# A change to a kernel

A Trainium2 kernel in Tile for eight cores. Each change is traced through the code before it is run; then its result is given, and at the end why.

## The inputs

From the reference program:

~~~python
kernel_name = 'mk_prb_d2_jaxref_r4_8b3d3a'
~~~

The reference program's inputs, by name, type and shape, before any split over the cores:

~~~text
L0_attn_x: bfloat16 [8, 1024, 256]
L0_attn_Wq: bfloat16 [256, 256]
L0_attn_Wk: bfloat16 [256, 256]
L0_attn_Wv: bfloat16 [256, 256]
L0_attn_Wo: bfloat16 [256, 256]
L0_ffn_W_gate: bfloat16 [256, 8]
L0_ffn_b_gate: bfloat16 [8]
L0_ffn_W1: bfloat16 [8, 256, 256]
L0_ffn_b1: bfloat16 [8, 256]
L0_ffn_W2: bfloat16 [8, 256, 256]
L0_ffn_b2: bfloat16 [8, 256]
L1_attn_Wq: bfloat16 [256, 256]
L1_attn_Wk: bfloat16 [256, 256]
L1_attn_Wv: bfloat16 [256, 256]
L1_attn_Wo: bfloat16 [256, 256]
L1_attn_bo: bfloat16 [256]
L1_ffn_We: bfloat16 [8, 256, 256]
L1_ffn_be: bfloat16 [8, 256]
L1_ffn_Wg: bfloat16 [256, 8]
L1_ffn_bg: bfloat16 [8]
~~~

## The kernel

This version passes the check below.

~~~python
from concourse import mybir, bass
AF = mybir.ActivationFunctionType
ALU = mybir.AluOpType
bf = mybir.dt.bfloat16
f32 = mybir.dt.float32
u32 = mybir.dt.uint32
SUM_MIN, SUM_MAX = 1e-8, 1e8
def input_shard_spec():
    return {"L0_attn_x": (("core_a", "core_b", "hbm"), None, None)}
class K:
    def __init__(self, tc, ins, out):
        self.tc, self.nc, self.ins, self.out = tc, tc.nc, ins, out
    def consts(self):
        nc, cp = self.nc, self.cp
        ident = self.ident = cp.tile([128, 128], bf, name="ident")
        nc.gpsimd.memset(ident[:], 1.0)
        nc.gpsimd.affine_select(ident[:], ident[:], pattern=[[-1, 128]], compare_op=ALU.is_equal, fill=0.0, base=0, channel_multiplier=1)
        par = cp.tile([128, 4], f32, name="par")
        self.half = cp.tile([128, 2], f32, name="half")
        nc.gpsimd.memset(par[:], 1.0)
        nc.gpsimd.affine_select(par[:], par[:], pattern=[[-32, 4]], compare_op=ALU.is_ge, fill=0.0, base=0, channel_multiplier=1)
        nc.gpsimd.affine_select(par[:], par[:], pattern=[[32, 4]], compare_op=ALU.is_ge, fill=0.0, base=15, channel_multiplier=-1)
        nc.vector.reduce_sum(self.half[:, 0:1], par[:], axis=mybir.AxisListType.X)
        nc.vector.tensor_scalar(self.half[:, 1:2], self.half[:, 0:1], -1.0, 1.0, op0=ALU.mult, op1=ALU.add)
        self.mhalf = cp.tile([128, 4], f32, name="mhalf")
        nc.gpsimd.memset(self.mhalf[:], -0.5)
        self.iota = cp.tile([128, 8], f32, name="iota")
        self.V, self.Vp = [], []
        for l in range(2):
            self.Vp.append(cp.tile([128, 8, 288], bf, name=f"V{l}"))
            self.V.append(self.Vp[l][:, :, 0:272].rearrange("p t (h d) -> p t h d", d=17))
        nc.gpsimd.memset(self.V[0][:, :, :, 16:17], 1.0)
        nc.gpsimd.memset(self.Vp[0][:, :, 272:288], 0.0)
        self.wpad = []
        for l in range(2):
            w = cp.tile([128, 4, 128], bf, name=f"wpad{l}")
            self.wpad.append(w)
    def load(self):
        nc, cp, ins = self.nc, self.cp, self.ins
        self.x = []
        xv = ins["L0_attn_x"][0].rearrange("(i p) d -> p i d", p=128)
        for g in range(2):
            self.x.append(cp.tile([128, 4, 256], bf, name=f"x{g}"))
        stage = self.ep.tile([128, 25, 256], bf, name="stage", tag="ev")
        self.raw = {}
        def attn_w(l, i, n, eng):
            t = stage[:, 8 * l + 2 * i:8 * l + 2 * i + 2, :]
            eng.dma_start(out=t, in_=ins[f"L{l}_attn_{n}"][:, :].rearrange("(a p) m -> p a m", p=128))
            self.raw[n, l] = t
        nc.sync.dma_start(out=self.x[0][:, 0:2, :], in_=xv[:, 0:2, :])
        attn_w(0, 0, "Wq", nc.scalar)
        attn_w(0, 1, "Wk", nc.sync)
        nc.scalar.dma_start(out=self.x[0][:, 2:4, :], in_=xv[:, 2:4, :])
        attn_w(0, 2, "Wv", nc.sync)
        attn_w(0, 3, "Wo", nc.scalar)
        for i, n in enumerate(("Wq", "Wk", "Wv", "Wo")):
            attn_w(1, i, n, nc.sync)
        self.Wg, self.bg = [], []
        self.brow = []
        for l in range(2):
            self.Wg.append(cp.tile([128, 2, 8], bf, name=f"Wg{l}"))
            self.bg.append(cp.tile([128, 8], bf, name=f"bg{l}"))
            self.brow.append(cp.tile([128, 256], bf, name=f"brow{l}"))
        self.b1 = cp.tile([128, 8, 2], bf, name="b1")
        self.b2 = cp.tile([8, 256], bf, name="b2")
        self.W1 = cp.tile([128, 8, 2, 256], bf, name="W1")
        self.W2 = cp.tile([128, 8, 2, 256], bf, name="W2")
        self.We = cp.tile([128, 8, 2, 256], bf, name="We")
        self.bflat = stage[:].rearrange("p s m -> p (s m)")[:, 4096:4096 + 2056]
        self.bpad = stage[:, 16:24, :].rearrange("p e (a c) -> p e a c", c=128)
        def gate_w(l, wn, bn):
            nc.sync.dma_start(out=self.Wg[l][:], in_=ins[wn][:, :].rearrange("(a p) e -> p a e", p=128))
            nc.sync.dma_start(out=self.bg[l][:], in_=ins[bn][:].partition_broadcast(128))
        def big(t, n):
            v = ins[n][:, :, :].rearrange("e (a p) h -> p e a h", p=128)
            for q in range(4):
                nc.sync.dma_start(out=t[:, 2 * q:2 * q + 2], in_=v[:, 2 * q:2 * q + 2])
        gate_w(0, "L0_ffn_W_gate", "L0_ffn_b_gate")
        nc.sync.dma_start(out=self.b1[:], in_=ins["L0_ffn_b1"][:, :].rearrange("e (a p) -> p e a", p=128))
        nc.sync.dma_start(out=self.x[1][:], in_=xv[:, 4:8, :])
        big(self.W2, "L0_ffn_W2")
        nc.sync.dma_start(out=self.b2[:], in_=ins["L0_ffn_b2"][:, :])
        big(self.W1, "L0_ffn_W1")
        gate_w(1, "L1_ffn_Wg", "L1_ffn_bg")
        big(self.We, "L1_ffn_We")
    def idle_consts(self):
        nc = self.nc
        for e in range(8):
            nc.gpsimd.memset(self.iota[:, e:e + 1], float(e))
        for l in range(2):
            nc.gpsimd.memset(self.wpad[l][:], 0.0)
            nc.gpsimd.memset(self.wpad[l][:, :, 8:9], 1.0)
            nc.gpsimd.memset(self.brow[l][:], 0.0)
        nc.gpsimd.memset(self.V[1][:, :, :, 16:17], 1.0)
        nc.gpsimd.memset(self.Vp[1][:, :, 272:288], 0.0)
        nc.gpsimd.memset(self.bflat, 0.0)
    def late_consts(self):
        nc = self.nc
        while self.slot < 1:
            yield None
        diag = self.bflat.rearrange("p (e x) -> p e x", x=257)[:, :, 0:129:128]
        nc.gpsimd.tensor_copy(diag, self.b1[:])
        self.nb1 = self.cp.tile([128, 8, 2], f32, name="nb1")
        nc.vector.tensor_scalar(self.nb1[:], self.b1[:], -1.0, None, op0=ALU.mult)
        nc.sync.dma_start(out=self.brow[1][0:8, :], in_=self.ins["L1_ffn_be"][:, :])
        nc.sync.dma_start(out=self.brow[1][8:9, :], in_=self.ins["L1_attn_bo"][:].unsqueeze(0))
        self.late = True
    def gtile(self, shape, dt, name):
        return self.gp.tile(shape, dt, name=name, tag="g")
    def transpose_weights(self, l, names):
        nc = self.nc
        ps = self.sp1.tile([128, 2, 2, 256], bf, name="wT_ps", tag="Sl")
        for j, n in enumerate(names):
            raw = self.raw[n, l]
            for mb in range(2):
                for nb in range(2):
                    nc.tensor.transpose(ps[:, j, mb, nb * 128:(nb + 1) * 128], raw[:, nb, mb * 128:(mb + 1) * 128], self.ident[:])
        for j, n in enumerate(names):
            t = self.cp.tile([128, 2, 256], bf, name=f"{n}T{l}")
            nc.scalar.copy(t[:], ps[:, j])
            self.WT[n, l] = t
    def bias_prep(self):
        nc = self.nc
        while self.slot < 2 or not self.late:
            yield None
        bp = self.bpad
        ps = self.gtile([128, 256], f32, "b2ps")
        for e in range(8):
            for hb in range(2):
                nc.tensor.matmul(ps[:], bp[:, e, hb, :], self.W2[:, e, hb, :], start=(e + hb == 0), stop=(e == 7 and hb == 1))
            if e in (1, 3, 5):
                yield 0.53, 0.0
        nc.vector.tensor_tensor(self.brow[0][0:8, :], ps[0:8, :], self.b2[:], op=ALU.add)
        yield 0.53, 0.35
    def ln_proj(self, l, h):
        nc = self.nc
        g, o = h // 2, 2 * (h % 2)
        first = l == 0 and h == 0
        while l == 1 and (0, h) not in self.fdone or l == 0 and h > 1 and self.slot < (0, 0, 3, 5)[h]:
            yield None
        src = self.x[g] if l == 0 else self.r[0, g]
        st = self.sp.tile([128, 2, 6], f32, name="st")
        mv = self.sp.tile([128, 2, 2], f32, name="mv")
        ve = self.sp.tile([128, 2], f32, name="ve")
        rs = self.sp.tile([128, 2], f32, name="rs")
        xn = self.wp.tile([128, 2, 256], bf, name="xn")
        for i in range(2):
            nc.vector.bn_stats(st[:, i, :], src[:, o + i, :])
        for i in range(2):
            nc.vector.bn_aggr(mv[:, i, :], st[:, i, :])
        nc.vector.tensor_scalar(ve[:], mv[:, :, 1], 1e-5, None, op0=ALU.add)
        nc.gpsimd.tensor_tensor(rs[:], ve[:], self.mhalf[:, 0:2], op=ALU.pow)
        yield 0.0, 0.95
        yield from self.after(1)
        for i in range(2):
            nc.vector.tensor_scalar(xn[:, i, :], src[:, o + i, :], mv[:, i, 0:1], rs[:, i:i + 1], op0=ALU.subtract, op1=ALU.mult)
        yield 0.0, 0.52
        yield from self.after(1)
        ps = self.gtile([128, 2, 256], bf, "xT_ps")
        for i in range(2):
            for c in range(2):
                nc.tensor.transpose(ps[:, c, i * 128:(i + 1) * 128], xn[:, i, c * 128:(c + 1) * 128], self.ident[:])
        if h % 2 == 0:
            self.xT[l, g] = self.xp.tile([128, 2, 512], bf, name="xT")
        xT = self.xT[l, g][:, :, o * 128:(o + 2) * 128]
        nc.vector.tensor_copy(xT, ps[:])
        self.xdone.add((l, h))
        yield 0.27, 0.35
        yield from self.after(1)
        for f in range(2):
            fs = slice(f * 128, (f + 1) * 128)
            pqk = self.gtile([128, 2, 256], f32, "pqk")
            for j, n in enumerate(("Wq", "Wk")):
                for mb in range(2):
                    nc.tensor.matmul(pqk[:, j, :], self.WT[n, l][:, mb, fs], xT[:, mb, :], start=(mb == 0), stop=(mb == 1))
            q = self.qp.tile([128, 2, 256], bf, name="q")
            k = self.kp.tile([128, 256], bf, name="k")
            if first and f == 0:
                nc.vector.tensor_scalar(q[:, 0, :], pqk[:, 0, :], self.half[:, 0:1], None, op0=ALU.mult)
                nc.scalar.activation(q[:, 1, :], pqk[:, 0, :], AF.Copy, scale=self.half[:, 1:2])
            else:
                nc.vector.tensor_tensor(q[:], pqk[:, 0, :].unsqueeze(1).to_broadcast([128, 2, 256]), self.half[:].unsqueeze(2).to_broadcast([128, 2, 256]), op=ALU.mult)
            nc.vector.tensor_copy(k[:], pqk[:, 1, :])
            self.Q[l, h, f], self.Kt[l, h, f] = q, k
            yield 0.53, 0.95
        pv = self.gtile([128, 2, 256], f32, "pv")
        for j in range(2):
            for mb in range(2):
                nc.tensor.matmul(pv[:, j, :], xT[:, mb, j * 128:(j + 1) * 128], self.WT["Wv", l][:, mb, :], start=(mb == 0), stop=(mb == 1))
        nc.vector.tensor_copy(self.V[l][:, 2 * h:2 * h + 2, :, 0:16], pv[:].rearrange("p j (h d) -> p j h d", d=16))
        self.Vdone.add((l, h))
        yield 0.53, 0.6
    def slots_of(self, l, h):
        half = [(l, h, 2, 2 * h + 1)]
        if (l, h) == (1, 3):
            return [(l, h, 3, kb) for kb in [2 * h, *range(2 * h)]] + [(l, h, 2, kb) for kb in [2 * h + 1, 2 * h, *range(2 * h)]]
        full = [[(l, h, f, kb) for kb in [2 * h, *range(2 * h)]] for f in range(2)]
        return full[0] + full[1] + half if (l, h) == (0, 0) else half + full[0] + full[1]
    def scores(self, slot):
        nc = self.nc
        l, h, f, kb = slot
        qs = slice(128, 256) if f == 2 else slice(0, 128) if f == 3 else slice(0, 256)
        S3 = self.Sp.tile([128, 3, 512], f32, name="S")
        S1 = self.sp1.tile([128, 512], f32, name="Sl", tag="Sl")
        for j, ff in enumerate((0, 1) if f > 1 else (f,)):
            K, Q = self.Kt[l, kb // 2, ff], self.Q[l, h, ff]
            for r in range(4):
                rr = slice(32 * r, 32 * r + 32)
                dst = S3[:, r, :] if r < 3 else S1[:]
                nc.tensor.matmul(dst[:, 256 * j:256 * j + 256] if f > 1 else dst, K[rr, (kb % 2) * 128:(kb % 2 + 1) * 128],
                                 Q[rr, :, qs], start=True, stop=True, tile_position=(32 * r, 0))
        return S3, S1
    def exps(self, slot, S):
        nc = self.nc
        l, h, f, kb = slot
        p3 = self.pp.tile([128, 3, 512], bf, name="P")
        p1 = self.pp.tile([128, 1, 512], bf, name="Pl")
        nc.scalar.activation(p3[:], S[0][:], AF.Exp, scale=0.25)
        nc.scalar.activation(p1[:, 0, :], S[1][:], AF.Exp, scale=0.25)
        if kb == (2 * h + 1 if f == 2 else 2 * h):
            for p, n in ((p3, 3), (p1, 1)):
                blocks = p[:].rearrange("p r (c q) -> p r c q", q=128)
                ap = blocks if f > 1 else blocks[:, :, 0:4:2, :]
                nc.gpsimd.affine_select(ap, ap, pattern=[[0, n], [0, 4 if f > 1 else 2], [1, 128]], compare_op=ALU.is_ge, fill=0.0, base=0, channel_multiplier=-1)
        return [p3[:, r, :] for r in range(3)] + [p1[:, 0, :]]
    def pv(self, l, h, f):
        nc = self.nc
        O = self.gtile([128, 2, 8, 32], f32, "O")
        order = [2 * h + 1, 2 * h, *range(2 * h)]
        first = True
        for i, kb in enumerate(order):
            part = kb == 2 * h + 1
            key = (l, h, 2 if part else f, kb)
            while key not in self.P or self.P[key][1] >= self.slot:
                yield None
            P = self.P[key][0]
            for qi in ((1,) if part else (0, 1)):
                for hh in range(8):
                    r, par = hh // 2, hh % 2
                    col = 256 * f + 128 * par if part else 256 * par + 128 * qi
                    hd = 17 * (8 * f + hh)
                    nc.tensor.matmul(O[:, qi, hh, :], P[r][:, col:col + 128], self.Vp[l][:, kb, hd:hd + 32],
                                     start=first, stop=(kb == order[-1]), skip_group_check=True)
                    first = False
            if i % 2 and kb != order[-1]:
                yield (0.8 if i == 1 else 0.85), 0.0
        la = self.lall[:, l, h, f]
        rl = self.sp.tile([128, 2, 8], f32, name="rl")
        if f == 0:
            self.osb[l, h] = self.op.tile([128, 2, 256], bf, name="osb")
        nc.vector.tensor_scalar(la, O[:, :, :, 16], 1e-12, None, op0=ALU.max)
        nc.vector.reciprocal(rl[:], la)
        nc.vector.tensor_tensor(self.osb[l, h][:, :, f * 128:(f + 1) * 128].rearrange("p q (h d) -> p q h d", d=16),
                                O[:, :, :, 0:16], rl[:].unsqueeze(3).to_broadcast([128, 2, 8, 16]), op=ALU.mult)
        yield (0.77 if h else 0.58), 0.7
    def pv_tile(self, l, h, qi):
        nc = self.nc
        f = 3 - qi
        order = [2 * h + qi, *([2 * h] if qi else []), *range(2 * h)]
        O = self.gtile([128, 2, 8, 32], f32, "O")
        first = True
        for i, kb in enumerate(order):
            key = (l, h, f, kb)
            while key not in self.P or self.P[key][1] >= self.slot:
                yield None
            P = self.P[key][0]
            for j in range(2):
                for hh in range(8):
                    col = 256 * j + 128 * (hh % 2)
                    hd = 17 * (8 * j + hh)
                    nc.tensor.matmul(O[:, j, hh, :], P[hh // 2][:, col:col + 128], self.Vp[l][:, kb, hd:hd + 32],
                                     start=first, stop=(kb == order[-1]), skip_group_check=True)
                    first = False
            if kb != order[-1]:
                yield 0.43, 0.0
        la = self.lall[:, l, h, :, qi]
        rl = self.sp.tile([128, 2, 8], f32, name="rl")
        if qi == 0:
            self.osb[l, h] = self.op.tile([128, 2, 256], bf, name="osb")
        nc.vector.tensor_scalar(la, O[:, :, :, 16], 1e-12, None, op0=ALU.max)
        nc.vector.reciprocal(rl[:], la)
        nc.vector.tensor_tensor(self.osb[l, h][:, qi, :].rearrange("p (f h d) -> p f h d", f=2, d=16),
                                O[:, :, :, 0:16], rl[:].unsqueeze(3).to_broadcast([128, 2, 8, 16]), op=ALU.mult)
        yield 0.43, 0.7
    def attention(self):
        slots = [s for l in range(2) for h in range(4) for s in self.slots_of(l, h)]
        ready = lambda s: all((s[0], s[1], f) in self.Q for f in ((0, 1) if s[2] > 1 else (s[2],)))
        last = (1, 3, 2)
        self.need(lambda: ready(slots[0]))
        S = self.scores(slots[0])
        self.need(lambda: (0, 0) in self.Vdone)
        for n, slot in enumerate(slots):
            self.slot = n
            l, h, f, kb = slot
            self.P[slot] = self.exps(slot, S), n
            if n + 1 < len(slots):
                self.need(lambda: ready(slots[n + 1]))
                S = self.scores(slots[n + 1])
            if n == 2:
                self.pvq += [((0, 0, f), self.pv(0, 0, f)) for f in range(2)]
            elif (l, h) != (0, 0):
                if slot[:3] == last:
                    end = slots[n - 1][:3] != last
                else:
                    end = (f < 2 or (l, h) == (1, 3)) and slots[n + 1][:3] != slot[:3]
                if end:
                    self.pvq.append(((l, h, f), self.pv(l, h, f) if f < 2 else self.pv_tile(l, h, 3 - f)))
            self.fill(1.0)
        self.slot += 1
        while self.pvq:
            if self.pump() is None:
                self.step(True)
    def gate(self, l, g, i0=0, i1=4):
        nc = self.nc
        n = i1 - i0
        while (l, 2 * g + i1 // 2 - 1) not in self.xdone:
            yield None
        xT = self.xT[l, g]
        ps = self.gtile([128, n, 8], f32, "lg_ps")
        for i in range(n):
            for mb in range(2):
                nc.tensor.matmul(ps[:, i, :], xT[:, mb, (i0 + i) * 128:(i0 + i + 1) * 128], self.Wg[l][:, mb, :], start=(mb == 0), stop=(mb == 1))
        lg = self.sp.tile([128, n, 8], f32, name="lg")
        nc.vector.tensor_tensor(lg[:], ps[:], self.bg[l][:].unsqueeze(1).to_broadcast([128, n, 8]), op=ALU.add)
        mx = self.sp.tile([128, n, 8], f32, name="mx")
        ix = self.sp.tile([128, n, 8], u32, name="ix")
        yield 0.2, 0.15
        for i in range(n):
            nc.vector.max(mx[:, i, :], lg[:, i, :])
            nc.vector.max_index(ix[:, i, :], mx[:, i, :], lg[:, i, :])
            if i % 2:
                yield 0.0, 0.6
        ixf = self.sp.tile([128, n, 2], f32, name="ixf")
        nc.vector.tensor_copy(ixf[:], ix[:, :, 0:2])
        if l == 0:
            gv = mx
        else:
            gv = self.sp.tile([128, n, 2], f32, name="gv")
            d = self.sp.tile([128, n], f32, name="d")
            ed = self.sp.tile([128, n], f32, name="ed")
            nc.vector.tensor_tensor(d[:], mx[:, :, 1], mx[:, :, 0], op=ALU.subtract)
            nc.scalar.activation(ed[:], d[:], AF.Exp)
            yield 0.0, 0.2
            yield from self.after(1)
            nc.vector.tensor_scalar(d[:], ed[:], 1.0, None, op0=ALU.add)
            nc.vector.reciprocal(gv[:, :, 0], d[:])
            nc.vector.tensor_tensor(gv[:, :, 1], gv[:, :, 0], ed[:], op=ALU.mult)
            yield 0.0, 0.4
        oh = self.sp.tile([128, n, 2, 8], f32, name="oh")
        nc.vector.tensor_tensor(oh[:], self.iota[:].unsqueeze(1).unsqueeze(1).to_broadcast([128, n, 2, 8]),
                                ixf[:].unsqueeze(3).to_broadcast([128, n, 2, 8]), op=ALU.is_equal)
        nc.vector.tensor_tensor(oh[:], oh[:], gv[:, :, 0:2].unsqueeze(3).to_broadcast([128, n, 2, 8]), op=ALU.mult)
        wpad = self.wpad[l]
        nc.vector.tensor_tensor(wpad[:, i0:i1, 0:8], oh[:, :, 0, :], oh[:, :, 1, :], op=ALU.add)
        yield 0.0, 0.5
        yield from self.after(1)
        pt = self.gtile([128, n, 128], bf, "wT2_ps")
        for i in range(n):
            nc.tensor.transpose(pt[:, i, :], wpad[:, i0 + i, :], self.ident[:])
        if i0 == 0:
            self.wT[l, g] = self.wp.tile([128, 512], bf, name="wT")
        ts = slice(i0 * 128, i1 * 128)
        wT = self.wT[l, g]
        nc.vector.tensor_copy(wT[:, ts], pt[:].rearrange("p i t -> p (i t)"))
        yield 0.27, 0.35
        before = {(0, 1): (0, 0), (1, 0): (0, 1), (1, 1): (1, 0)}.get((l, g))
        while i0 == 0 and before and self.hcnt.get((*before, 1)) != 8:
            yield None
        dr = self.drp.tile([8, n * 128], bf, name=f"wd{l}{g}{i0}")
        nc.sync.dma_start(out=dr[:, :], in_=wT[0:8, ts])
        if i0 == 0:
            self.wbc[l, g] = self.bp.tile([128, 8, 512], bf, name="wbc")
        nc.sync.dma_start(out=self.wbc[l, g][:, :, ts], in_=dr[:, :].partition_broadcast(128))
        self.gslot[l, g, i0] = self.slot
        yield 0.0, 0.0
    def hidden(self, l, g, i0=0, i1=4):
        nc = self.nc
        before = {(1, 0): (0, 0), (1, 1): (0, 1)}.get((l, g))
        while (l, g, i0) not in self.gslot or (self.slot < self.gslot[l, g, i0] + (4 if l + g else 3) and not self.rush) or (before and i0 == 0 and self.rows.get(before, 0) < 4):
            yield None
        xT, wbc = self.xT[l, g], self.wbc[l, g]
        if i0 == 0:
            self.hs[l, g] = self.hp.tile([128, 8, 2, 512], bf, name="hs")
        hs, ts = self.hs[l, g], slice(i0 * 128, i1 * 128)
        for e in range(8):
            if l == 0:
                for hb in range(2):
                    ph = self.gtile([128, 512], f32, "ph")
                    for mb in range(2):
                        nc.tensor.matmul(ph[:], self.W1[:, e, mb, hb * 128:(hb + 1) * 128], xT[:, mb, :], start=(mb == 0), stop=(mb == 1))
                    nc.vector.scalar_tensor_tensor(hs[:, e, hb, :], ph[:], self.nb1[:, e, hb:hb + 1], wbc[:, e, :], op0=ALU.max, op1=ALU.mult)
                    yield 0.53, 0.66
            else:
                nc.vector.tensor_tensor(hs[:, e, :, ts], xT[:, :, ts], wbc[:, e, ts].unsqueeze(1).to_broadcast([128, 2, (i1 - i0) * 128]), op=ALU.mult)
                yield 0.0, 0.15 * (i1 - i0)
            for i in range(i0, i1, 2):
                self.hcnt[l, g, i // 2] = e + 1
    def moe(self, l, g):
        nc = self.nc
        while self.hcnt.get((l, g, 0), 0) < (8 if l == 0 else 4):
            yield None
        hs, wT = self.hs[l, g], self.wT[l, g]
        W = self.W2 if l == 0 else self.We
        src = self.x[g] if l == 0 else self.r[0, g]
        r = self.r[l, g] = self.rp.tile([128, 4, 256], f32, name="r")
        for i in range(4):
            ts = slice(i * 128, (i + 1) * 128)
            while self.hcnt.get((l, g, i // 2), 0) < 4:
                yield None
            py = self.gtile([128, 256], f32, "py")
            nc.tensor.matmul(py[:], wT[:, ts], self.brow[l][:], start=True, stop=False)
            for e in range(8):
                while self.hcnt[l, g, i // 2] <= e:
                    yield None
                for hb in range(2):
                    nc.tensor.matmul(py[:], hs[:, e, hb, ts], W[:, e, hb, :], start=False, stop=(e == 7 and hb == 1))
                if e % 2 and e < 7:
                    yield 0.55, 0.0
            nc.vector.tensor_tensor(r[:, i, :], py[:], src[:, i, :], op=ALU.add)
            self.rows[l, g] = i + 1
            yield 0.55, 0.35
    def fin(self, l, h, qi=None):
        nc = self.nc
        g, o = h // 2, 2 * (h % 2) + (qi or 0)
        js = (0, 1) if qi is None else (qi,)
        n = len(js)
        while self.rows.get((l, g), 0) < o + n:
            yield None
        yield from self.after(1)
        osb, r = self.osb[l, h], self.r[l, g]
        pt = self.gtile([128, n, 2, 128], bf, "oT_ps")
        for c in range(2):
            for j in range(n):
                nc.tensor.transpose(pt[:, j, c, :], osb[:, js[j], c * 128:(c + 1) * 128], self.ident[:])
        oT = self.wp.tile([128, n, 2, 128], bf, name="oT")
        nc.vector.tensor_copy(oT[:], pt[:])
        yield 0.27, 0.35
        yield from self.after(1)
        po = self.gtile([128, n, 256], f32, "po")
        for j in range(n):
            for c in range(2):
                nc.tensor.matmul(po[:, j, :], oT[:, j, c, :], self.WT["Wo", l][:, c, :], start=(c == 0), stop=(c == 1))
        if l == 0:
            dst = r[:, o:o + n, :]
        else:
            w = 256 * n + (2 if qi == 1 else 0)
            ob = self.obp.tile([128, w], bf, name="ob")
            dst = ob[:, 0:256 * n].rearrange("p (i d) -> p i d", d=256)
            if qi == 1:
                self.range_flag(ob[:, 256:258])
        nc.vector.tensor_tensor(dst, po[:], r[:, o:o + n, :], op=ALU.add)
        self.fdone.add((l, h))
        yield 0.27 * n, 0.6
        if l == 1:
            self.share(2 * h + (qi or 0), n, ob)
            if qi != 0:
                self.shared.add(h)
            yield 0.0, 0.0
    def range_flag(self, dst):
        nc = self.nc
        la = self.lall[:].rearrange("p l h f q e -> p (l h f q e)")
        ext = self.cp.tile([128, 2], f32, name="ext")
        bad = self.cp.tile([128, 2], f32, name="bad")
        nc.vector.tensor_reduce(ext[:, 0:1], la, axis=mybir.AxisListType.X, op=ALU.max)
        nc.vector.tensor_reduce(ext[:, 1:2], la, axis=mybir.AxisListType.X, op=ALU.min)
        nc.vector.tensor_scalar(bad[:, 0:1], ext[:, 0:1], SUM_MAX, None, op0=ALU.is_gt)
        nc.vector.tensor_scalar(bad[:, 1:2], ext[:, 1:2], SUM_MIN, None, op0=ALU.is_lt)
        nc.vector.tensor_copy(dst, bad[:])
    def any_flag(self, ev):
        nc = self.nc
        fl = self.cp.tile([128, 1], f32, name="fl")
        flb = self.cp.tile([128, 1], bf, name="flb")
        ones = self.cp.tile([128, 1], bf, name="ones")
        cnt = self.cp.tile([1, 1], mybir.dt.int32, name="cnt")
        nc.vector.memset(ones[:], 1.0)
        nc.vector.tensor_reduce(fl[:], ev[:, :, 256:258], axis=mybir.AxisListType.XY, op=ALU.max)
        nc.vector.tensor_copy(flb[:], fl[:])
        ps = self.gtile([1, 1], f32, "flag_ps")
        nc.tensor.matmul(ps[:], flb[:], ones[:], start=True, stop=True)
        nc.vector.tensor_copy(cnt[:], ps[:])
        return nc.values_load(cnt[0:1, 0:1], min_val=0, max_val=128)
    def share(self, t, n, ob):
        tc, nc = self.tc, self.nc
        ev = self.ev = self.ep.tile([128, 8, ob.shape[1]], bf, name="ev", tag="ev")
        with tc.collective(replica_groups=[list(range(8))], shared_outs=[ev[:]], sems=1) as cc:
            inc = cc.remote_dma_broadcast_einops(ev[:], ob[:], remote_sem=cc.sems[0], repeat="R p c -> S p R c")
            cc.wait_inc(cc.sems[0], inc, acquire=[ev[:]])
        engines = (nc.sync, nc.scalar)
        for i in range(2):
            if n == 1:
                p = slice(64 * i, 64 * i + 64)
                engines[i].dma_start(out=self.out[:, 128 * t + 64 * i:128 * t + 64 * i + 64, :].rearrange("r p d -> p r d"), in_=ev[p, :, 0:256])
            else:
                rows = slice(128 * (t + i), 128 * (t + i) + 128)
                engines[i].dma_start(out=self.out[:, rows, :].rearrange("r p d -> p r d"), in_=ev[:, :, 256 * i:256 * i + 256])
    def max_attention(self, l, h):
        nc = self.nc
        osb = self.osb[l, h] = self.op.tile([128, 2, 256], bf, name="osb")
        for qi in range(2):
            nk = 2 * h + qi + 1
            for f in range(2):
                O = self.gtile([128, 8, 32], f32, "O")
                first = True
                for hh in range(8):
                    r, par = hh // 2, hh % 2
                    rr = slice(32 * r, 32 * r + 32)
                    S = self.Sp.tile([128, 1024], f32, name="Sq")
                    for c in range(0, nk, 2):
                        w = min(256, 128 * (nk - c))
                        nc.tensor.matmul(S[:, 128 * c:128 * c + w], self.Q[l, h, f][rr, par, 128 * qi:128 * qi + 128],
                                         self.Kt[l, c // 2, f][rr, 0:w], start=True, stop=True, tile_position=(32 * r, 0))
                    n = 128 * nk
                    s = self.fp.tile([128, 1024], f32, name="s")
                    nc.vector.tensor_copy(s[:, 0:n], S[:, 0:n])
                    nc.gpsimd.affine_select(s[:, n - 128:n], s[:, n - 128:n], pattern=[[-1, 128]], compare_op=ALU.is_ge, fill=-1e30, base=0, channel_multiplier=1)
                    m = self.sp.tile([128, 1], f32, name="m")
                    nm = self.sp.tile([128, 1], f32, name="nm")
                    nc.vector.reduce_max(m[:], s[:, 0:n], axis=mybir.AxisListType.X)
                    nc.vector.tensor_scalar(nm[:], m[:], -0.25, None, op0=ALU.mult)
                    p = self.fp.tile([128, 1024], bf, name="p")
                    nc.scalar.activation(p[:, 0:n], s[:, 0:n], AF.Exp, bias=nm[:], scale=0.25)
                    pt = self.Tp.tile([128, 8, 128], bf, name="pt")
                    for kb in range(nk):
                        nc.tensor.transpose(pt[:, kb, :], p[:, 128 * kb:128 * kb + 128], self.ident[:])
                    pT = self.fp.tile([128, 8, 128], bf, name="pT")
                    nc.vector.tensor_copy(pT[:, 0:nk], pt[:, 0:nk])
                    hd = 17 * (8 * f + hh)
                    for kb in range(nk):
                        nc.tensor.matmul(O[:, hh, :], pT[:, kb, :], self.Vp[l][:, kb, hd:hd + 32], start=first, stop=(kb == nk - 1), skip_group_check=True)
                        first = False
                la = self.sp.tile([128, 8], f32, name="la")
                nc.vector.tensor_scalar(la[:], O[:, :, 16], 1e-12, None, op0=ALU.max)
                nc.vector.reciprocal(la[:], la[:])
                nc.vector.tensor_tensor(osb[:, qi, f * 128:(f + 1) * 128].rearrange("p (h d) -> p h d", d=16),
                                        O[:, :, 0:16], la[:].unsqueeze(2).to_broadcast([128, 8, 16]), op=ALU.mult)
    def recompute(self):
        def drain(gen):
            for _ in gen:
                pass
        self.rush, self.slot = True, 10 ** 6
        self.fresh()
        for l in range(2):
            for h in range(4):
                drain(self.ln_proj(l, h))
            for h in range(4):
                self.max_attention(l, h)
            for g in range(2):
                drain(self.gate(l, g))
                drain(self.hidden(l, g))
                drain(self.moe(l, g))
            for h in range(4):
                drain(self.fin(l, h))
    def add(self, name, gen, bulk=False):
        q = self.queues[bulk]
        if name in ("p11", "p12", "f02"):
            at = [i for i, (n, _) in enumerate(q) if n in ("g10", "g11")]
            if at:
                q.insert(at[0], (name, gen))
                return
        later = [i for i, (n, _) in enumerate(q) if n[0] == "h"] if not bulk and name[0] != "h" else []
        q.insert(later[0] if later else len(q), (name, gen))
    def after(self, n):
        s = self.slot + (n if self.slot > 3 else 0)
        while self.slot < s and not self.rush:
            yield None
    def step(self, bulk, urgent=False):
        q = self.queues[bulk]
        for item in list(q):
            if urgent and item[0][0] == "h":
                continue
            c = next(item[1], -1)
            if c == -1:
                q.remove(item)
                print("filler", item[0], "done at", self.slot)
            elif c is not None:
                return c
            elif bulk:
                return None
    def pump(self):
        while self.pvq:
            key, gen = self.pvq[0]
            self.need(lambda: (key[0], key[1]) in self.Vdone)
            c = next(gen, -1)
            if c != -1:
                return c
            self.pvq.pop(0)
            if key[2] == 1:
                self.done(*key[:2])
            elif key[2] > 1:
                self.add(f"f13{3 - key[2]}", self.fin(1, 3, 3 - key[2]))
    def beside(self):
        while self.side:
            c = next(self.side[0], -1)
            if c != -1:
                return c
            self.side.pop(0)
    def fill(self, w):
        pe = self.pe = min(self.pe, 0.4) + (self.pe_rate if self.slot < 48 else 1.45) * w
        dve = self.dve = min(self.dve, 0.4) + self.dve_rate * w
        kinds = [lambda: self.step(False), self.pump, lambda: self.step(True)]
        for _ in range(3):
            c = self.beside()
            if c:
                self.dve -= c[1]
        idle = 0
        k = 0
        while self.pe > 0.2 and self.dve > 0.2 and idle < 3:
            c = kinds[k % 3]()
            k += 1
            if c is None:
                idle += 1
                continue
            idle = 0
            self.pe -= c[0]
            self.dve -= c[1]
    def need(self, ready):
        if not ready(): print("FORCED", self.slot, [n for n, _ in self.queues[0]], [n for n, _ in self.queues[1]])
        stuck = 0
        while not ready():
            self.rush = self.step(False, True) is None
            if self.rush:
                self.beside()
                if self.step(True) is None:
                    self.pump()
                stuck += 1
                assert stuck < 200
        self.rush = False
    def fresh(self):
        self.xT, self.Q, self.Kt = {}, {}, {}
        self.hcnt, self.gslot, self.hs, self.P, self.rows = {}, {}, {}, {}, {}
        self.Vdone, self.shared, self.fdone, self.xdone = set(), set(), set(), set()
        self.osb, self.wT, self.wbc, self.r = {}, {}, {}, {}
    def run(self):
        from contextlib import ExitStack
        tc, nc = self.tc, self.nc
        def pools(es, **bufs):
            for n, b in bufs.items():
                setattr(self, n, es.enter_context(tc.sbuf_pool(name=n, bufs=b)))
            self.drp = es.enter_context(tc.tile_pool(name="dr", bufs=1, space=bass.MemoryType.DRAM))
        with tc.sbuf_pool(name="const", bufs=1) as self.cp:
            with ExitStack() as es:
                pools(es, sp=4, wp=3, xp=3, qp=6, kp=12, pp=10, op=5, bp=1, hp=2, rp=3, ep=2, obp=2)
                self.Sp = es.enter_context(tc.psum_pool(name="S", bufs=1))
                self.sp1 = es.enter_context(tc.psum_pool(name="Sl", bufs=2))
                self.gp = es.enter_context(tc.psum_pool(name="g", bufs=3))
                self.WT = {}
                self.fresh()
                self.rush = self.late = False
                self.pe, self.dve, self.pe_rate, self.dve_rate = 0, 0, 1.8, 2.0
                self.queues, self.side, self.pvq, self.slot, self.guard = ([], []), [], [], 0, True
                self.load()
                with tc.high_priority():
                    self.consts()
                self.lall = self.cp.tile([128, 2, 4, 2, 2, 8], f32, name="lall")
                with tc.manual_schedule(engines={mybir.EngineType.PE, mybir.EngineType.DVE, mybir.EngineType.Pool}):
                    self.main()
                flags = self.any_flag(self.ev)
            with tc.If(flags > 0):
                with ExitStack() as es:
                    pools(es, sp=2, wp=2, xp=2, qp=16, kp=16, fp=2, op=4, bp=1, hp=1, rp=4, ep=2, obp=2)
                    self.Sp = es.enter_context(tc.psum_pool(name="S", bufs=2))
                    self.Tp = es.enter_context(tc.psum_pool(name="T", bufs=1))
                    self.gp = es.enter_context(tc.psum_pool(name="g", bufs=2))
                    self.guard = False
                    self.recompute()
    def done(self, l, h):
        self.add(f"f{l}{h}", self.fin(l, h))
        if l == 0:
            part = (1, h // 2, 2 * (h % 2), 2 * (h % 2) + 2)
            chains = [(f"p1{h}", self.ln_proj(1, h)), (f"g1{h}", self.gate(*part))]
            for c in chains[::-1] if h == 3 else chains:
                self.add(*c)
            self.side.append(self.hidden(*part))
    def main(self):
        self.transpose_weights(0, ("Wq", "Wk"))
        for h in range(2):
            p = self.ln_proj(0, h)
            next(p)
            self.add(f"p0{h}", p)
        p00, p01 = (p for _, p in self.queues[0])
        self.transpose_weights(0, ("Wv", "Wo"))
        next(p00)
        next(p00)
        next(p01)
        self.transpose_weights(1, ("Wq", "Wk"))
        next(p00)
        next(p01)
        self.transpose_weights(1, ("Wv", "Wo"))
        self.idle_consts()
        self.add("g00", self.gate(0, 0))
        self.add("late", self.late_consts())
        self.add("p02", self.ln_proj(0, 2))
        self.add("p03", self.ln_proj(0, 3))
        self.add("g01", self.gate(0, 1))
        self.add("bias", self.bias_prep(), bulk=True)
        for l in range(2):
            for g in range(2):
                if l == 0:
                    self.add(f"h{l}{g}", self.hidden(l, g), bulk=True)
                self.add(f"m{l}{g}", self.moe(l, g), bulk=True)
        self.attention()
        self.need(lambda: 3 in self.shared)
def kernel(tc, ins, outs):
    K(tc, ins, outs[0]).run()
~~~

## The check

Each version is built for the chip and then run in the instruction-level simulator with its race detector on. The run must end, and the outputs must be finite and agree with the reference within bounds. A version can fail by a data race, a semaphore race, a deadlock, NaN or inf, wrong values, a read of memory that it has not written, or a refusal by the build. The simulator fills memory that was never written with NaN and refuses most reads of bytes that still belong to an earlier tile. Tile gives a tile its slot at its first write; tiles of one tag take their slots in the order in which the code first writes them, while other ready work may be reordered; a deadlock over slots is found when the kernel is built. The race detector takes semaphore waits and drains, with what follows from them, as order. Queue order serves between TensorE's matmuls and transposes, except in the row-tile case below; on another engine it does not order a compute instruction's write after an earlier compute instruction's read, whatever the distance. It also counts as data races, when nothing orders them, two engines on one PSUM bank and 32-partition quadrant, reads included; two matmuls from different row tiles of one tiling mode into one bank and quadrant; and two Pool instructions in which different Q7 cores both read or both write the same 16 partitions, the cores being counted from each operand's start partition. A wait on an engine's compute instruction covers its earlier compute instructions. Most reads of SBUF or PSUM bytes last written under another tensor's name are refused, padding included.

## Change 1, to the kernel above

~~~diff
--- before.py
+++ after.py
@@ -363,27 +363,36 @@
         wT = self.wT[l, g]
         nc.vector.tensor_copy(wT[:, ts], pt[:].rearrange("p i t -> p (i t)"))
         yield 0.27, 0.35
-        before = {(0, 1): (0, 0), (1, 0): (0, 1), (1, 1): (1, 0)}.get((l, g))
-        while i0 == 0 and before and self.hcnt.get((*before, 1)) != 8:
+        before = {(1, 0): (0, 0), (1, 1): (0, 1)}.get((l, g))
+        while i0 and (l, g, 0) not in self.gslot or i0 == 0 and before and self.hcnt.get((*before, 1)) != 8:
             yield None
         dr = self.drp.tile([8, n * 128], bf, name=f"wd{l}{g}{i0}")
         nc.sync.dma_start(out=dr[:, :], in_=wT[0:8, ts])
         if i0 == 0:
             self.wbc[l, g] = self.bp.tile([128, 8, 512], bf, name="wbc")
         nc.sync.dma_start(out=self.wbc[l, g][:, :, ts], in_=dr[:, :].partition_broadcast(128))
-        self.gslot[l, g, i0] = self.slot
+        for i in range(i0, i1, 2):
+            self.gslot[l, g, i] = self.slot
         yield 0.0, 0.0
     def hidden(self, l, g, i0=0, i1=4):
         nc = self.nc
         before = {(1, 0): (0, 0), (1, 1): (0, 1)}.get((l, g))
-        while (l, g, i0) not in self.gslot or (self.slot < self.gslot[l, g, i0] + (4 if l + g else 3) and not self.rush) or (before and i0 == 0 and self.rows.get(before, 0) < 4):
+        while (l, g, i0) not in self.gslot or (self.slot < self.gslot[l, g, i0] + 4 and not self.rush) or (before and i0 == 0 and self.rows.get(before, 0) < 4):
             yield None
         xT, wbc = self.xT[l, g], self.wbc[l, g]
         if i0 == 0:
             self.hs[l, g] = self.hp.tile([128, 8, 2, 512], bf, name="hs")
         hs, ts = self.hs[l, g], slice(i0 * 128, i1 * 128)
         for e in range(8):
-            if l == 0:
+            if l == 0 and i1 - i0 == 2:
+                ph = self.gtile([128, 2, 256], f32, "ph")
+                for hb in range(2):
+                    for mb in range(2):
+                        nc.tensor.matmul(ph[:, hb, :], self.W1[:, e, mb, hb * 128:(hb + 1) * 128], xT[:, mb, ts], start=(mb == 0), stop=(mb == 1))
+                for hb in range(2):
+                    nc.vector.scalar_tensor_tensor(hs[:, e, hb, ts], ph[:, hb, :], self.nb1[:, e, hb:hb + 1], wbc[:, e, ts], op0=ALU.max, op1=ALU.mult)
+                yield 0.53, 0.75
+            elif l == 0:
                 for hb in range(2):
                     ph = self.gtile([128, 512], f32, "ph")
                     for mb in range(2):
@@ -395,15 +404,17 @@
                 yield 0.0, 0.15 * (i1 - i0)
             for i in range(i0, i1, 2):
                 self.hcnt[l, g, i // 2] = e + 1
-    def moe(self, l, g):
-        nc = self.nc
-        while self.hcnt.get((l, g, 0), 0) < (8 if l == 0 else 4):
+    def moe(self, l, g, i0=0, i1=4):
+        nc = self.nc
+        while self.hcnt.get((l, g, i0 // 2), 0) < (8 if l == 0 else 4):
             yield None
         hs, wT = self.hs[l, g], self.wT[l, g]
         W = self.W2 if l == 0 else self.We
         src = self.x[g] if l == 0 else self.r[0, g]
-        r = self.r[l, g] = self.rp.tile([128, 4, 256], f32, name="r")
-        for i in range(4):
+        if i0 == 0:
+            self.r[l, g] = self.rp.tile([128, 4, 256], f32, name="r")
+        r = self.r[l, g]
+        for i in range(i0, i1):
             ts = slice(i * 128, (i + 1) * 128)
             while self.hcnt.get((l, g, i // 2), 0) < 4:
                 yield None
@@ -639,7 +650,7 @@
             self.drp = es.enter_context(tc.tile_pool(name="dr", bufs=1, space=bass.MemoryType.DRAM))
         with tc.sbuf_pool(name="const", bufs=1) as self.cp:
             with ExitStack() as es:
-                pools(es, sp=4, wp=3, xp=3, qp=6, kp=12, pp=10, op=5, bp=1, hp=2, rp=3, ep=2, obp=2)
+                pools(es, sp=4, wp=3, xp=3, qp=6, kp=12, pp=10, op=5, bp=2, hp=2, rp=3, ep=2, obp=2)
                 self.Sp = es.enter_context(tc.psum_pool(name="S", bufs=1))
                 self.sp1 = es.enter_context(tc.psum_pool(name="Sl", bufs=2))
                 self.gp = es.enter_context(tc.psum_pool(name="g", bufs=3))
@@ -695,9 +706,10 @@
         self.add("bias", self.bias_prep(), bulk=True)
         for l in range(2):
             for g in range(2):
-                if l == 0:
-                    self.add(f"h{l}{g}", self.hidden(l, g), bulk=True)
-                self.add(f"m{l}{g}", self.moe(l, g), bulk=True)
+                for i0, i1 in ((0, 2), (2, 4)) if (l, g) == (0, 1) else ((0, 4),):
+                    if l == 0:
+                        self.add(f"h{l}{g}{i0}", self.hidden(l, g, i0, i1), bulk=True)
+                    self.add(f"m{l}{g}{i0}", self.moe(l, g, i0, i1), bulk=True)
         self.attention()
         self.need(lambda: 3 in self.shared)
 def kernel(tc, ins, outs):
~~~

### Trace

1. The diff, hunk by hunk.
   - `gate`: `before` loses the `(0, 1): (0, 0)` entry and remaps (1,0) to (0,0) and (1,1) to (0,1). A part with `i0` nonzero also waits for `(l, g, 0)` in `gslot`. `gslot` is now written for each even `i` of the range. Touches tag "wbc" and the DRAM tiles "wd…".
   - `hidden`: the delay becomes 4 slots throughout. A new l = 0 branch for two-row parts uses one PSUM tile `ph` of [128, 2, 256] f32 (tag "g") and writes `hs[:, e, hb, ts]`.
   - `moe`: takes `i0, i1`; tile `r` is made only at `i0 == 0`.
   - `run`: `bp=1` becomes `bp=2` in the main pools.
   - `main`: hidden and moe for (0,1) are queued as parts (0,2) and (2,4); the others stay whole.

2. Order of the "wbc" slots. The tiles are written in the order (0,0), (0,1), (1,0), (1,1). With two slots, (1,0) takes the slot of (0,0) and (1,1) that of (0,1).
   - `before` for (1,0) is (0,0), and `self.hcnt.get((*before, 1)) != 8` holds the gate until `hidden(0,0)` has issued e = 7. That whole call sets `hcnt[0,0,0]` and `hcnt[0,0,1]`.
   - For (1,1), `hcnt[0,1,1]` is set by part (2,4), since `i // 2` = 1 there, and reaches 8 at its e = 7. The part (0,2) sets only `hcnt[0,1,0]`. A part (2,4) running before (0,2) would be the risk. Can it? The bulk `step` returns as soon as an item yields None, so items run in queue order and (0,2) comes first. This closes.

3. `gslot` keys.
   - `gate(0,1)` runs with range(0, 4, 2) and writes (0,1,0) and (0,1,2). The part call `hidden(0,1,2,4)` tests `(l, g, i0)` = (0,1,2), which is present.
   - `gate(0,0)` also writes an unused (0,0,2).
   - Layer 1 parts run range(0,2,2) and range(2,4,2), giving keys 0 and 2 as before.
   - The new wait of a part at `i0` = 2 guarantees `self.wbc[l, g]` exists before it is indexed. A stalled non-bulk generator yields None, and `step(False)` moves on to the next item, so part 0 can proceed. No cycle.

4. The new `ph` tile. 2 × 256 × 4 = 2048 bytes, one bank.
   - For hb = 0, mb = 0 starts and mb = 1 stops in columns 0–255; then hb = 1 does the same in 256–511.
   - Does the second start destroy the first half? The Trainium skill (PSUM page) says a first matmul clears the bits of the whole bank, not the data. The hb = 0 group is complete by then, so its sums stay.
   - The two VectorE reads come after all four matmuls, so no group is reopened.
   - Operands: `W1` stationary [128, 128], `xT[:, mb, ts]` moving [128, 256], both bf16. `scalar_tensor_tensor` reads [128, 256] from PSUM, a [128, 1] f32 scalar and SBUF `wbc[:, e, ts]`, so only one tensor input is in PSUM. Legal.
   - `hs[:, e, hb, ts]` covers columns 0–255 in the first part and 256–511 in the second, so all of `hs` is written before use.

5. `moe` parts.
   - `moe(0,1,0,2)` waits for `hcnt[0,1,0]` = 8, creates `r`, and does rows 0 and 1, setting `rows` = 2. `fin(0,2)` needs o + n = 2 and may go on.
   - `moe(0,1,2,4)` waits for `hcnt[0,1,1]` = 8, reuses `self.r[0,1]`, and ends at `rows` = 4. `fin(0,3)` needs 4.
   - Row i reads `hs` columns of its own half only.
   - "hs" still has one tile per (l, g) and `hp=2`; `hidden(1,1,0,2)` waits for `rows[0,1]` ≥ 4. This closes. `moe` called whole from `recompute` keeps the defaults.

6. Does the second "wbc" slot fit? The tile is 8 × 512 × 2 = 8192 bytes per partition. The sum for the main pools, all open together, rounds small tiles to 32 bytes.
   - const, bufs 1: ident 256; par, half, mhalf, iota 128; two V 9216; two wpad 2048; two x 4096; Wg and bg 128; brow 1024; b1 and b2 544; W1, W2, We 24576; nb1 64; eight transposed weights 8192; lall 1024; ext, bad, fl, flb, ones, cnt 192. Total 51488.
   - sp: st 64, mv, ve, rs 96, rl 64, lg, mx, ix 384, ixf, gv, d, ed 128, oh 256: 992 × 4 = 3968.
   - wp: xn, wT, oT 3072 × 3 = 9216.
   - xp: 2048 × 3 = 6144. qp: 1024 × 6 = 6144. kp: 512 × 12 = 6144.
   - pp: (3072 + 1024) × 10 = 40960.
   - op: 1024 × 5 = 5120.
   - hp: 16384 × 2 = 32768.
   - rp: 4096 × 3 = 12288.
   - ep: tag "ev" is sized by `stage`, 25 × 256 × 2 = 12800, × 2 = 25600.
   - obp: 1024 × 2 = 2048.
   - Without bp: 51488 + 3968 + 9216 + 18432 + 40960 + 5120 + 32768 + 12288 + 25600 + 2048 = 201888.

7. Against the limit. The Trainium skill's SBUF page gives 224 KiB active less a 16 KiB descriptor scratch, about 208 KiB = 212992 bytes.
   - Before: 201888 + 8192 = 210080, which leaves 2912 bytes. This agrees with the passing build.
   - After: 201888 + 16384 = 218272, which is 5280 bytes too many.
   - Could small-tile padding explain it away? The small tiles together are far too few: dropping all rounding recovers well under 1 KiB.
   - Could a pool be closed earlier? All but `const`, which is opened around it, enter the one `ExitStack`, which stays open past `main()`. `stage` shares tag "ev" with the output tiles and both slots keep its size.
   - Could the scratch be left out, since the printed `dma_start` calls go out on `nc.sync` and `nc.scalar`? Nothing printed drops the carveout. Without it the limit would be 229376 and the pools would fit; that is the remaining doubt.
   - The recompute pools still have `bp=1` and far smaller totals.

8. Weighing. The scheduling rewrite holds: slot reuse of "wbc", the two-part `hidden`, the shared `ph` bank and the two-part `moe` all close on printed lines. The fault met first is `bp=2`, which asks for 218272 bytes per partition where about 212992 are usable. It does not depend on any schedule and comes at build time. The forecast is a refusal for lack of SBUF space.

Verdict before the run: the build refuses it (chance of passing: 20 in 100).

### Result

The version was refused by the build.

~~~text
ValueError: Not enough space for pool "ep" with 25 kb per partition, max_allocated=0 in MemoryType.SB. There was 21.6875 kb per partition left
Pool allocated at kernel.py:719
~~~

## Trying a fix

Steps 6 to 8 found this fault. The message agrees: "ep" needs 2 × 12800 = 25600 bytes, with 21.6875 kb = 22208 left; "obp" adds 2048, so 5440 bytes are missing, near the trace's 5280. Moving `bflat` out of `stage` into an "hs" slot recovers 9216 and keeps `bp=2`.

~~~diff
--- before.py
+++ after.py
@@ -42,5 +42,5 @@
         for g in range(2):
             self.x.append(cp.tile([128, 4, 256], bf, name=f"x{g}"))
-        stage = self.ep.tile([128, 25, 256], bf, name="stage", tag="ev")
+        stage = self.ep.tile([128, 16, 256], bf, name="stage", tag="ev")
         self.raw = {}
         def attn_w(l, i, n, eng):
@@ -67,6 +67,7 @@
         self.W2 = cp.tile([128, 8, 2, 256], bf, name="W2")
         self.We = cp.tile([128, 8, 2, 256], bf, name="We")
-        self.bflat = stage[:].rearrange("p s m -> p (s m)")[:, 4096:4096 + 2056]
-        self.bpad = stage[:, 16:24, :].rearrange("p e (a c) -> p e a c", c=128)
+        bias = self.hp.tile([128, 2056], bf, name="bflat", tag="hs")
+        self.bflat = bias[:]
+        self.bpad = bias[:, 0:2048].rearrange("p (e a c) -> p e a c", a=2, c=128)
         def gate_w(l, wn, bn):
             nc.sync.dma_start(out=self.Wg[l][:], in_=ins[wn][:, :].rearrange("(a p) e -> p a e", p=128))
@@ -382,5 +383,5 @@
         xT, wbc = self.xT[l, g], self.wbc[l, g]
         if i0 == 0:
-            self.hs[l, g] = self.hp.tile([128, 8, 2, 512], bf, name="hs")
+            self.hs[l, g] = self.hp.tile([128, 8, 2, 512], bf, name="hs", tag="hs")
         hs, ts = self.hs[l, g], slice(i0 * 128, i1 * 128)
         for e in range(8):
~~~

Each "ev" slot falls to 8192 bytes, set by the output tiles, so about 3776 bytes stay free. `bflat` uses the first "hs" slot; `hs` of (0,1) follows it, and the bulk queue issues `bias_prep` before any `hidden`, so its readers come first. The main risk was hidden by the refusal: the split `moe` lets `ln_proj(1, 2)` come earlier, perhaps before the (0,3) scores have released their "q" and "k" slots. That is judged less likely than a pass. Chance of passing: 72 in 100.

The patched version passed the check.

The run confirms that the pools fit with `bp=2` and that moving `bflat` into an "hs" slot passes the check; no deadlock arose, though the run does not show whether `ln_proj(1, 2)` came earlier. The patched version was not run on a chip. The patch cures the fault and keeps the whole change. It gives up a little slack: `hs` of (0,1) now has to wait for the last read of `bflat`. The added `tag="hs"` on the `hs` line was not tested alone.

## Why change 1 failed

All pools open together have to fit one partition, and a shared tag is sized by its largest tile in every slot. The first half of the rule is what the message enforces; the usable size agrees with the Trainium skill's SBUF page. Before the change the single "wbc" slot protected these lines: "ep" and "obp" still fitted, with 2752 bytes to spare, less than the 8192 that a second slot takes.

On a chip. The build refuses this version, so no program exists and nothing reaches a chip.

The trace in hindsight. Steps 6 and 7 decided it, by the real cause: one more 8192-byte "wbc" slot. Step 6's terms recount to the same 201888.

Step 7 is false by 160 bytes: "leaves 2912 bytes" should be 2752, and "5280 bytes too many" should be 5440. Step 6's items before "ep", with two "wbc" slots, add to 190624, which would leave 22368 of 212992, not 22208. What holds the 160 bytes is not printed.

Step 7's doubt about the scratch is settled: 190624 + 22208 = 212832, so the carveout counts and 229376 was not available.

Steps 2 to 5 were not put to the test in the simulator in the failing version, since the build stopped at the pools. The patched version keeps their lines with `bp=2` and passed, which bears out the conclusion that the scheduling part of the change holds there.

To carry over. When a change raises a pool's `bufs`, enlarges a tag's largest tile or adds a tag, add up every pool open at the same time against about 208 KiB per partition, sizing each shared tag by its largest tile, such as `stage` under "ev".
